# A change to a kernel

A Trainium2 kernel in Tile for eight cores. Each change is traced through the code before it is run; then its result is given, and at the end why.

## The inputs

From the reference program:

~~~python
kernel_name = 'mk_prb_d1_jaxref_r8_ba71ea'
~~~

The reference program's inputs, by name, type and shape, before any split over the cores:

~~~text
L0_attn_x: bfloat16 [4, 512, 256]
L0_attn_pre_norm_w: bfloat16 [256]
L0_attn_w_a: bfloat16 [256, 256]
L0_attn_w_i: bfloat16 [256, 256]
L0_attn_w_v: bfloat16 [256, 256]
L0_attn_out_proj_w: bfloat16 [256, 256]
L0_attn_decay_bias: bfloat16 [256]
L0_attn_ffn_norm_w: bfloat16 [256]
L0_attn_w_gate_up: bfloat16 [256, 2048]
L0_attn_w_down: bfloat16 [1024, 256]
L0_ffn_w_router: bfloat16 [256, 8]
L0_ffn_w_fc: bfloat16 [8, 256, 256]
L0_ffn_w_proj: bfloat16 [8, 256, 256]
~~~

## The kernel

This version passes the check below.

~~~python
from contextlib import ExitStack
import concourse.bass as bass
import concourse.tile as tile
from concourse import mybir
from concourse.libnrt import PhysicalAddress, get_dma_mask_from_physical, logical_to_physical_core_id
BF = mybir.dt.bfloat16
F32 = mybir.dt.float32
ALU = mybir.AluOpType
ACTF = mybir.ActivationFunctionType
ET = mybir.EngineType
HELD = mybir.DependencyInfo(mybir.DependencyClass.Sync, mybir.DependencyReason.DATA)
def input_shard_spec():
    return {"L0_attn_x": (("core_a", "core_b"), "hbm", None)}
def kernel(tc, ins, outs):
    nc = tc.nc
    out = outs[0]
    x = ins["L0_attn_x"].rearrange("b (t p) c -> p (b t) c", p=128)
    groups = [list(range(8))]
    V, A, G, T = nc.vector, nc.scalar, nc.gpsimd, nc.tensor
    with (
        tc.sbuf_pool(name="w", bufs=1) as wp,
        tc.sbuf_pool(name="s", bufs=1) as sp,
        tc.sbuf_pool(name="r", bufs=8) as rp,
        tc.psum_pool(name="ps", bufs=6) as pp,
        tc.psum_pool(name="acc", bufs=1) as accp,
        ExitStack() as es,
        tc.manual_schedule(engines={ET.PE, ET.DVE, ET.Activation, ET.Pool}),
    ):
        def ps(dt=F32):
            if dt == F32:
                return pp.tile([128, 2, 256], F32, name="ps")
            return pp.tile([128, 4, 256], BF, name="ps")
        def sb(shape, dt, name):
            return sp.tile(shape, dt, name=name)
        x_sb = sb([128, 2, 256], BF, "x_sb")
        nc.sync.dma_start(x_sb[:], x)
        wr = wp.tile([128, 2, 8], BF, name="wr")
        vecs = sb([128, 3, 2], BF, "vecs")
        w_aiv = wp.tile([128, 3, 2, 256], BF, name="w_aiv")
        def ld_vec(n, name):
            with nc.allow_non_contiguous_dma("small vectors"):
                nc.sync.dma_start(vecs[:, n, :], ins[name].rearrange("(k p) -> p k", p=128))
        with nc.allow_non_contiguous_dma("small vectors"):
            nc.scalar.dma_start(vecs[:, 0, :], ins["L0_attn_pre_norm_w"].rearrange("(k p) -> p k", p=128))
            nc.scalar.dma_start(wr[:], ins["L0_ffn_w_router"].rearrange("(k p) e -> p k e", p=128))
        for j, n in ((0, "L0_attn_w_a"), (1, "L0_attn_w_i"), (2, "L0_attn_w_v")):
            if j == 1:
                ld_vec(1, "L0_attn_decay_bias")
            nc.sync.dma_start(w_aiv[:, j, :, :], ins[n].rearrange("(k p) d -> p k d", p=128))
        wfc = [wp.tile([128, 2, 2, 256], BF, name=f"wfc{q}") for q in range(4)]
        wpj = [wp.tile([128, 2, 2, 256], BF, name=f"wpj{q}") for q in range(4)]
        wo = wp.tile([128, 2, 256], BF, name="wo")
        wgu = [wp.tile([128, 2, 2, 512], BF, name=f"wgu{h}") for h in range(2)]
        wd = wp.tile([128, 8, 256], BF, name="wd")
        def ld_fc(q):
            nc.sync.dma_start(wfc[q][:], ins["L0_ffn_w_fc"][2 * q : 2 * q + 2].rearrange("e (k p) d -> p e k d", p=128))
        def ld_pj(q):
            return nc.sync.dma_start(wpj[q][:], ins["L0_ffn_w_proj"][2 * q : 2 * q + 2].rearrange("e (k p) d -> p e k d", p=128))
        ld_fc(0); ld_fc(1); ld_fc(2); ld_pj(0); ld_fc(3)
        nc.sync.dma_start(wo[:], ins["L0_attn_out_proj_w"].rearrange("(k p) d -> p k d", p=128))
        ld_pj(1)
        ld_vec(2, "L0_attn_ffn_norm_w")
        gu = ins["L0_attn_w_gate_up"].rearrange("(k p) (g h c) -> p k g h c", p=128, g=2, h=2)
        def ld_gu(h, after=None):
            for k in range(2):
                for g in range(2):
                    ld = nc.sync.dma_start(wgu[h][:, k, g], gu[:, k, g, h, :])
                    if after is not None:
                        tc.add_manual_dep(ld.ins, after.ins.name, HELD)
        ld_gu(0)
        states = sb([128, 8, 2], F32, "states")
        every = [sb([128, 7, 256], BF, f"every{t}") for t in range(2)]
        cc = es.enter_context(tc.collective(replica_groups=groups, shared_outs=[states[:], every[0][:], every[1][:]], sems=3))
        dm = sb([128, 512], BF, "dm")
        V.memset(dm[:], 0.0)
        tiny = sb([128, 8], F32, "tiny")
        V.memset(tiny[:], 0.5)
        ones = sb([128, 128], BF, "ones")
        G.memset(ones[:], 1.0)
        ident = sb([128, 128], BF, "ident")
        G.affine_select(out=ident[:], in_=ones[:], compare_op=ALU.is_equal, fill=0.0, base=0, pattern=[[-1, 128]], channel_multiplier=1)
        eps5 = sb([128, 1], F32, "eps5")
        G.memset(eps5[:], 1e-5)
        eps11 = sb([128, 1], F32, "eps11")
        G.memset(eps11[:], 1e-11)
        eps6 = sb([128, 1], F32, "eps6")
        G.memset(eps6[:], 1e-6)
        onef = sb([128, 1], F32, "onef")
        G.memset(onef[:], 1.0)
        d1 = sb([128, 512], F32, "d1")
        G.memset(d1[:], 0.0)
        qx = sb([128, 2, 4], F32, "qx")
        G.memset(qx[:], 1e-10)
        pick = sb([128, 16], F32, "pick")
        G.memset(pick[:], 0.0)
        vf = sb([128, 3, 2], F32, "vf")
        A.activation(tiny[:, 0:1], tiny[:, 1:2], ACTF.Sqrt)
        def dummy(n, cols=512):
            p = ps()
            for _ in range(n):
                T.matmul(p[:].rearrange("p m n -> p (m n)")[:, 0:cols], dm[:, 0:128], dm[:, 0:cols], start=True, stop=True)
        dummy(5)
        pid = G.partition_id()
        idx = nc.s_assert_within(G.snap(pid + 8 - 9 * (pid % 2)), 0, 14)
        G.memset(pick[:, bass.ds(idx, 1)], 1.0)
        tk = [slice(0, 128), slice(128, 256)]
        mv = sb([128, 2, 2], F32, "mv")
        sts = [sb([128, 6], F32, f"st{t}") for t in range(2)]
        for t in range(2):
            V.bn_stats(sts[t][:], x_sb[:, t, :])
        for t in range(2):
            V.bn_aggr(mv[:, t, :], sts[t][:])
        sd = sb([128, 2, 2], F32, "sd")
        rg = sb([128, 2, 2], F32, "rg")
        def transposes(src, pt=None, ts=range(2)):
            pt = ps(BF) if pt is None else pt
            for t in ts:
                for k in range(2):
                    T.transpose(pt[:, k, t * 128 : t * 128 + 128], src[:, t, k * 128 : k * 128 + 128], ident[:])
            return pt
        ptx = transposes(x_sb)
        xT = sb([128, 2, 256], BF, "xT")
        dummy(2)
        V.tensor_copy(xT[:], ptx[:, 0:2, :])
        A.activation(sd[:, 1, :], mv[:, :, 1], ACTF.Sqrt, bias=eps11[:], scale=1.0 + 1e-6)
        A.activation(sd[:, 0, :], mv[:, :, 1], ACTF.Sqrt, bias=eps5[:])
        A.activation(tiny[:, 2:3], tiny[:, 1:2], ACTF.Sigmoid)
        nmean = sb([128, 2], F32, "nmean")
        G.tensor_copy(vf[:, 0], vecs[:, 0])
        w_s = wp.tile([128, 3, 2, 256], BF, name="w_s")
        G.tensor_copy(vf[:, 1], vecs[:, 1])
        for j, k in ((0, 0), (0, 1), (2, 0)):
            G.tensor_scalar(w_s[:, j, k], w_aiv[:, j, k], vf[:, 0, k : k + 1], None, ALU.mult)
        A.activation(w_s[:, 2, 1], w_aiv[:, 2, 1], ACTF.Copy, scale=vf[:, 0, 1:2])
        V.tensor_scalar(nmean[:], mv[:, :, 0], -1.0, None, ALU.mult)
        V.reciprocal(rg[:, 1, :], sd[:, 1, :])
        hb = sb([128, 2, 256], BF, "hb")
        dg = sb([128, 2, 128], BF, "dg")
        for t in range(2):
            V.tensor_scalar(hb[:, t, :], x_sb[:, t, :], mv[:, t, 0:1], rg[:, 1, t : t + 1], ALU.subtract, ALU.mult)
        pth = [ps(BF) for _ in range(2)]
        for t in range(2):
            for k in range(2):
                T.transpose(pth[k][:, 0, tk[t]], hb[:, t, k * 128 : k * 128 + 128], ident[:])
        pl = ps()[:].rearrange("p m n -> p (m n)")
        for t in range(2):
            for k in range(2):
                T.matmul(pl[:, 8 * t : 8 * t + 8], xT[:, k, t * 128 : t * 128 + 128], wr[:, k, :], start=(k == 0), stop=(k == 1))
        for k in range(2):
            T.matmul(pl[:, 16:24], ones[:], wr[:, k, :], start=(k == 0), stop=(k == 1))
        hT = sb([128, 2, 256], BF, "hT")
        V.reciprocal(rg[:, 0, :], sd[:, 0, :])
        for k in range(2):
            V.tensor_scalar(w_s[:, 1, k], w_aiv[:, 1, k], vf[:, 0, k : k + 1], None, ALU.mult)
        for k in range(2):
            V.tensor_copy(hT[:, k, :], pth[k][:, 0, :])
        g1 = sb([128, 2], F32, "g1")
        lr = sb([128, 8], F32, "lr")
        V.tensor_copy(lr[:], pl[:, 16:24])
        V.tensor_mul(g1[:], rg[:, 0, :], sd[:, 1, :])
        lg = sb([128, 2, 8], F32, "lg")
        top = sb([128, 2, 8], F32, "top")
        ge = sb([128, 2, 2, 8], F32, "ge")
        dv = sb([128, 2], F32, "dv")
        w12 = sb([128, 2, 2], F32, "w12")
        wt = sb([128, 2, 8], BF, "wt")
        g2 = sb([128, 2], F32, "g2")
        for t in range(2):
            V.scalar_tensor_tensor(lg[:, t], lr[:], nmean[:, t : t + 1], pl[:, 8 * t : 8 * t + 8], ALU.mult, ALU.add)
        for t in range(2):
            V.max(top[:, t, :], lg[:, t, :])
        V.tensor_sub(dv[:], top[:, :, 0], top[:, :, 1])
        V.tensor_mul(dv[:], dv[:], rg[:, 0, :])
        def proj(j):
            p = ps()
            for m in range(2):
                for k in range(2):
                    T.matmul(p[:, m, :], w_s[:, j, k, m * 128 : m * 128 + 128], hT[:, k, :], start=(k == 0), stop=(k == 1))
            return p
        ac = sb([128, 512], F32, "ac")
        a = sb([128, 512], F32, "a")
        sq = sb([128, 512], F32, "sq")
        cp = sb([128, 512], F32, "cp")
        d1v = d1[:].rearrange("p (c q) -> p c q", q=64)[:, :, 0]
        av = a[:].rearrange("p (c q) -> p c q", q=64)[:, :, 0]
        msl = [slice(0, 256), slice(256, 512)]
        pa = [ps() for _ in range(2)]
        for m in range(2):
            for k in range(2):
                T.matmul(pa[m][:, 0, :], w_s[:, 0, k, m * 128 : m * 128 + 128], hT[:, k, :], start=(k == 0), stop=(k == 1))
            A.activation(a[:, msl[m]], pa[m][:, 0, :], ACTF.Sigmoid, bias=vf[:, 1, m : m + 1])
            G.tensor_scalar(d1v[:, 4 * m : 4 * m + 4], av[:, 4 * m : 4 * m + 4], 1e-10, 1e10, ALU.max, ALU.mult)
            V.tensor_scalar(ac[:, msl[m]], a[:, msl[m]], 1e-10, 1.0, ALU.max, ALU.min)
            if m == 0:
                V.tensor_scalar(dg[:, 0, :], ident[:], g1[:, 0:1], None, ALU.mult)
            if m == 1:
                for j in range(2):
                    V.tensor_tensor(ge[:, j], lg[:], top[:, :, j : j + 1].to_broadcast([128, 2, 8]), ALU.is_ge)
            V.tensor_tensor_scan(cp[:, msl[m]], ac[:, msl[m]], d1[:, msl[m]], 0.0, ALU.mult, ALU.max)
        pi = proj(1)
        pv = proj(2)
        ig = sb([128, 512], F32, "ig")
        A.activation(ig[:], pi[:].rearrange("p m n -> p (m n)"), ACTF.Sigmoid)
        G.tensor_mul(g2[:], g1[:], g1[:])
        for m in range(2):
            G.tensor_mul(sq[:, msl[m]], a[:, msl[m]], a[:, msl[m]])
        for j in range(2):
            A.activation(w12[:, j], dv[:], ACTF.Sigmoid, scale=1.0 - 2.0 * j)
        G.tensor_sub(ge[:, 1], ge[:, 1], ge[:, 0])
        G.tensor_mul(w12[:], w12[:], g2[:].unsqueeze(1).to_broadcast([128, 2, 2]))
        for j in range(2):
            G.tensor_mul(ge[:, j], ge[:, j], w12[:, j, :].unsqueeze(2).to_broadcast([128, 2, 8]))
        G.tensor_add(wt[:], ge[:, 0], ge[:, 1])
        r = [None] * 8
        phs = [None] * 8
        pws = [None] * 4
        rw = [None] * 8
        hw = [None] * 8
        wB = [None] * 4
        acc = [accp.tile([128, 256], F32, name=f"acc{t}") for t in range(2)]
        def fc(e):
            q, j = divmod(e, 2)
            ph = ps()
            for m in range(2):
                for k in range(2):
                    T.matmul(ph[:, m, :], wfc[q][:, j, k, m * 128 : m * 128 + 128], hT[:, k, :], start=(k == 0), stop=(k == 1))
            phs[e] = ph
        def relu(e):
            r[e] = rp.tile([128, 2, 256], BF, name="r")
            A.activation(r[e][:], phs[e][:], ACTF.Relu)
        def wb(q):
            pw = ps()
            for e in range(2):
                for t in range(2):
                    T.matmul(pw[:, e, t * 128 : t * 128 + 128], wt[:, t, 2 * q + e : 2 * q + e + 1].to_broadcast([128, 128]), ident[:], start=True, stop=True)
            pws[q] = pw
        def wcopy(q):
            wB[q] = sb([128, 2, 256], BF, f"wB{q}")
            A.copy(wB[q][:], pws[q][:])
        def rmul(e, eng):
            q, j = divmod(e, 2)
            rw[e] = rp.tile([128, 2, 256], BF, name="rw")
            eng.tensor_mul(rw[e][:], r[e][:], wB[q][:, j, :].unsqueeze(1).to_broadcast([128, 2, 256]))
        def hmul(e):
            hw[e] = rp.tile([128, 2, 256], BF, name="hw")
            V.tensor_mul(hw[e][:], rw[e][:], r[e][:])
        def pj(e, ts=range(2)):
            q, j = divmod(e, 2)
            for t in ts:
                for k in range(2):
                    T.matmul(acc[t][:], hw[e][:, k, t * 128 : t * 128 + 128], wpj[q][:, j, k, :], start=(e == 0 and k == 0), stop=False, skip_group_check=True)
        fc(0); relu(0)
        fc(1); fc(2); fc(3); fc(4)
        wb(0)
        iv = sb([128, 512], F32, "iv")
        w1 = sb([128, 512], F32, "w1")
        u2 = sb([128, 512], F32, "u2")
        s = sb([128, 512], F32, "s")
        yl = sb([128, 2, 256], BF, "yl")
        mine = sb([128, 2], F32, "mine")
        for m in range(2):
            V.tensor_mul(iv[:, msl[m]], ig[:, msl[m]], pv[:, m, :])
        for m in range(2):
            V.scalar_tensor_tensor(w1[:, msl[m]], cp[:, msl[m]], 1.0, iv[:, msl[m]], ALU.min, ALU.mult)
        A.activation(s[:, msl[0]], sq[:, msl[0]], ACTF.Sqrt, bias=onef[:], scale=-1.0)
        A.activation(s[:, msl[1]], sq[:, msl[1]], ACTF.Sqrt, bias=onef[:], scale=-1.0)
        V.tensor_scalar(dg[:, 1, :], ident[:], g1[:, 1:2], None, ALU.mult)
        for m in range(2):
            V.scalar_tensor_tensor(u2[:, msl[m]], s[:, msl[m]], 1e-4, w1[:, msl[m]], ALU.max, ALU.mult)
        for m in range(2):
            V.tensor_tensor_scan(yl[:, m, :], ac[:, msl[m]], u2[:, msl[m]], 0.0, ALU.mult, ALU.add)
        sent = V.tensor_copy(mine[:], yl[:, :, 255])
        relu(1); wcopy(0); relu(2)
        wb(1); wcopy(1)
        relu(3); relu(4)
        cpe = cp[:].rearrange("p (m j q) -> p m j q", m=2, q=64)
        tot = sb([128, 2, 4], F32, "tot")
        G.tensor_scalar(tot[:], cpe[:, :, :, 63], 1e-10, None, ALU.mult)
        for j in range(1, 4):
            G.tensor_mul(qx[:, :, j], qx[:, :, j - 1], tot[:, :, j - 1])
        P = sb([128, 2, 256], BF, "P")
        for m in range(2):
            G.tensor_mul(P[:, m, :].rearrange("p (j q) -> p j q", q=64), cpe[:, m], qx[:, m, :].unsqueeze(2).to_broadcast([128, 4, 64]))
        inc = cc.remote_dma_broadcast_einops(states[:], mine[:], remote_sem=cc.sems[2], repeat="R p f -> S p R f")
        cc.wait_inc(cc.sems[2], inc, acquire=[states[:]])
        tc.add_manual_dep(ld_pj(2).ins, sent.ins.name, HELD)
        ld_gu(1, sent)
        tc.add_manual_dep(ld_pj(3).ins, sent.ins.name, HELD)
        for q in range(2):
            ld = nc.sync.dma_start(wd[:, 4 * q : 4 * q + 4], ins["L0_attn_w_down"][512 * q : 512 * q + 512].rearrange("(k p) d -> p k d", p=128))
            tc.add_manual_dep(ld.ins, sent.ins.name, HELD)
        po = [ps() for _ in range(2)]
        def out_proj(t, y, start):
            for k in range(2):
                T.matmul(po[t][:, 0, :], y[:, k, tk[t]], wo[:, k, :], start=(start and k == 0), stop=(not start and k == 1), skip_group_check=True)
        wb(2); fc(5)
        for t in range(2):
            out_proj(t, yl, True)
        wcopy(2); relu(5)
        fc(6); wb(3)
        for t in range(2):
            T.matmul(po[t][:, 0, :], dg[:, t, :], hb[:, t, :], start=False, stop=False, skip_group_check=True)
        rmul(0, V)
        hmul(0)
        rmul(2, G); rmul(3, G); rmul(4, G)
        s_in = sb([128, 2], F32, "s_in")
        jk = sb([128, 2, 8], F32, "jk")
        yc = sb([128, 2, 256], BF, "yc")
        for m in range(2):
            V.scalar_tensor_tensor(jk[:, m], states[:, :, m], 1.0, pick[:, 0:8], ALU.mult, ALU.mult, accum_out=s_in[:, m : m + 1])
        h2 = sb([128, 2, 256], BF, "h2")
        h2T = sb([128, 2, 256], BF, "h2T")
        ssq = sb([128, 2], F32, "ssq")
        junk = sb([128, 2, 256], BF, "junk")
        r2 = sb([128, 2], F32, "r2")
        for m in range(2):
            V.tensor_scalar(yc[:, m], P[:, m], s_in[:, m : m + 1], None, ALU.mult)
        for t in range(2):
            out_proj(t, yc, False)
        for t in range(2):
            A.activation(junk[:, t, :], po[t][:, 0, :], ACTF.Square, accum_out=ssq[:, t : t + 1])
            A.activation(ssq[:, t : t + 1], ssq[:, t : t + 1], ACTF.Sqrt, bias=eps6[:], scale=1.0 / 256)
        rmul(1, V)
        hmul(1)
        hmul(2)
        pj(0); pj(1); pj(2)
        wcopy(3)
        def trans2(t):
            return transposes(h2, ps(BF), (t,))
        def scale2(t, p):
            V.tensor_tensor(h2T[:, :, tk[t]], p[:, 0:2, tk[t]], vf[:, 2, :].unsqueeze(2).to_broadcast([128, 2, 128]), ALU.mult)
        V.reciprocal(r2[:, 0:1], ssq[:, 0:1])
        V.tensor_copy(vf[:, 2], vecs[:, 2])
        V.tensor_scalar(h2[:, 0, :], po[0][:, 0, :], r2[:, 0:1], None, ALU.mult)
        p0 = trans2(0)
        V.reciprocal(r2[:, 1:2], ssq[:, 1:2])
        A.activation(h2[:, 1, :], po[1][:, 0, :], ACTF.Copy, scale=r2[:, 1:2])
        hmul(3)
        scale2(0, p0)
        relu(6)
        pj(3)
        hmul(4)
        A.activation(tiny[:, 4:5], tiny[:, 1:2], ACTF.Silu)
        acts = [[None] * 2 for _ in range(2)]
        ups = [[None] * 2 for _ in range(2)]
        def gate_up(t, h, mid=None):
            pg, pu = ps(), ps()
            for g, p in ((0, pg), (1, pu)):
                p = p[:].rearrange("p m n -> p (m n)")
                for f in range(4):
                    for k in range(2):
                        T.matmul(p[:, f * 128 : f * 128 + 128], wgu[h][:, k, g, f * 128 : f * 128 + 128], h2T[:, k, tk[t]], start=(k == 0), stop=(k == 1))
            if mid is not None:
                mid()
            sl_ = rp.tile([128, 512], BF, name="silu")
            A.activation(sl_[:], pg[:].rearrange("p m n -> p (m n)"), ACTF.Silu)
            acts[t][h] = sb([128, 512], BF, f"act{t}{h}")
            ups[t][h] = (sl_, pu)
        def act(t, h):
            sl_, pu = ups[t][h]
            V.tensor_mul(acts[t][h][:], sl_[:], pu[:].rearrange("p m n -> p (m n)"))
        def down(t, fs=range(8)):
            for f in fs:
                T.matmul(acc[t][:], acts[t][f // 4][:, (f % 4) * 128 : (f % 4) * 128 + 128], wd[:, f, :], start=False, stop=(f == 7), skip_group_check=True)
        fin = [sb([128, 256], BF, f"fin{t}") for t in range(2)]
        def finish(t):
            V.tensor_add(fin[t][:], acc[t][:], xfs[t][:])
        xfs = [sb([128, 256], F32, f"xf{t}") for t in range(2)]
        def xf_add(t):
            V.tensor_add(xfs[t][:], po[t][:, 0, :], x_sb[:, t, :])
        gate_up(0, 0, lambda: scale2(1, trans2(1)))
        rmul(5, G); rmul(6, G)
        xf_add(0); xf_add(1)
        fc(7); relu(7)
        pj(4)
        hmul(5)
        act(0, 0)
        gate_up(0, 1)
        pj(5)
        hmul(6)
        act(0, 1)
        gate_up(1, 0)
        rmul(7, V)
        hmul(7)
        pj(6)
        act(1, 0)
        gate_up(1, 1)
        act(1, 1)
        pj(7, (0,))
        down(0)
        finish(0)
        pj(7, (1,))
        down(1)
        finish(1)
        outv = out.rearrange("b (h t p) c -> p t (b h) c", h=2, t=2)
        recv = cc.sems
        for arm in tc.SwitchCoreId([ET.Pool, ET.SP], n=128):
            rank = arm.logical % 8
            phys = [logical_to_physical_core_id(arm.logical - rank + r, arm.node_id_4) for r in range(8)]
            masks = [get_dma_mask_from_physical(p, phys[0]) for p in phys]
            if rank == 0:
                cc.wait_entry_barrier(synchronizes=[every[0][:], every[1][:]])
                for t in range(2):
                    nc.sync.dma_start(outv[:, t, 0], fin[t][:])
                    cc.wait_inc(recv[t], sum(m.bit_count() for m in masks[1:]), acquire=[every[t][:]])
                    nc.sync.dma_start(outv[:, t, 1:8], every[t][:])
            else:
                pa = PhysicalAddress.from_phys(phys[0], node_id=arm.node_id_4)
                for t in range(2):
                    cc.remote_dma(every[t][:, rank - 1, :], fin[t][:], remote_sem=recv[t], pid=pa.pnc, routing_id=pa.rid, dma_engine_mask=masks[rank])
~~~

## The check

Each version is built for the chip and then run in the instruction-level simulator with its race detector on. The run must end, and the outputs must be finite and agree with the reference within bounds. A version can fail by a data race, a semaphore race, a deadlock, NaN or inf, wrong values, a read of memory that it has not written, or a refusal by the build. The simulator fills memory that was never written with NaN and refuses most reads of bytes that still belong to an earlier tile. Tile gives a tile its slot at its first write; tiles of one tag take their slots in the order in which the code first writes them, while other ready work may be reordered; a deadlock over slots is found when the kernel is built.

## Change 1, to the kernel above

~~~diff
--- before.py
+++ after.py
@@ -122,18 +122,20 @@
         xT = sb([128, 2, 256], BF, "xT")
         dummy(2)
         V.tensor_copy(xT[:], ptx[:, 0:2, :])
-        A.activation(sd[:, 1, :], mv[:, :, 1], ACTF.Sqrt, bias=eps11[:], scale=1.0 + 1e-6)
+        for t in range(2):
+            A.activation(sd[:, 1, t : t + 1], mv[:, t, 1:2], ACTF.Sqrt, bias=eps11[:], scale=1.0 + 1e-6)
         A.activation(sd[:, 0, :], mv[:, :, 1], ACTF.Sqrt, bias=eps5[:])
         A.activation(tiny[:, 2:3], tiny[:, 1:2], ACTF.Sigmoid)
         nmean = sb([128, 2], F32, "nmean")
         G.tensor_copy(vf[:, 0], vecs[:, 0])
         w_s = wp.tile([128, 3, 2, 256], BF, name="w_s")
-        G.tensor_copy(vf[:, 1], vecs[:, 1])
         for j, k in ((0, 0), (0, 1), (2, 0)):
             G.tensor_scalar(w_s[:, j, k], w_aiv[:, j, k], vf[:, 0, k : k + 1], None, ALU.mult)
+            if j == 0 and k == 0:
+                G.tensor_copy(vf[:, 1], vecs[:, 1])
         A.activation(w_s[:, 2, 1], w_aiv[:, 2, 1], ACTF.Copy, scale=vf[:, 0, 1:2])
-        V.tensor_scalar(nmean[:], mv[:, :, 0], -1.0, None, ALU.mult)
-        V.reciprocal(rg[:, 1, :], sd[:, 1, :])
+        for t in range(2):
+            V.reciprocal(rg[:, 1, t : t + 1], sd[:, 1, t : t + 1])
         hb = sb([128, 2, 256], BF, "hb")
         dg = sb([128, 2, 128], BF, "dg")
         for t in range(2):
@@ -150,10 +152,11 @@
             T.matmul(pl[:, 16:24], ones[:], wr[:, k, :], start=(k == 0), stop=(k == 1))
         hT = sb([128, 2, 256], BF, "hT")
         V.reciprocal(rg[:, 0, :], sd[:, 0, :])
-        for k in range(2):
-            V.tensor_scalar(w_s[:, 1, k], w_aiv[:, 1, k], vf[:, 0, k : k + 1], None, ALU.mult)
+        V.tensor_scalar(nmean[:], mv[:, :, 0], -1.0, None, ALU.mult)
+        V.tensor_scalar(w_s[:, 1, 0], w_aiv[:, 1, 0], vf[:, 0, 0:1], None, ALU.mult)
         for k in range(2):
             V.tensor_copy(hT[:, k, :], pth[k][:, 0, :])
+        V.tensor_scalar(w_s[:, 1, 1], w_aiv[:, 1, 1], vf[:, 0, 1:2], None, ALU.mult)
         g1 = sb([128, 2], F32, "g1")
         lr = sb([128, 8], F32, "lr")
         V.tensor_copy(lr[:], pl[:, 16:24])
@@ -171,52 +174,12 @@
             V.max(top[:, t, :], lg[:, t, :])
         V.tensor_sub(dv[:], top[:, :, 0], top[:, :, 1])
         V.tensor_mul(dv[:], dv[:], rg[:, 0, :])
-        def proj(j):
-            p = ps()
-            for m in range(2):
-                for k in range(2):
-                    T.matmul(p[:, m, :], w_s[:, j, k, m * 128 : m * 128 + 128], hT[:, k, :], start=(k == 0), stop=(k == 1))
-            return p
-        ac = sb([128, 512], F32, "ac")
-        a = sb([128, 512], F32, "a")
-        sq = sb([128, 512], F32, "sq")
-        cp = sb([128, 512], F32, "cp")
-        d1v = d1[:].rearrange("p (c q) -> p c q", q=64)[:, :, 0]
-        av = a[:].rearrange("p (c q) -> p c q", q=64)[:, :, 0]
-        msl = [slice(0, 256), slice(256, 512)]
-        pa = [ps() for _ in range(2)]
-        for m in range(2):
-            for k in range(2):
-                T.matmul(pa[m][:, 0, :], w_s[:, 0, k, m * 128 : m * 128 + 128], hT[:, k, :], start=(k == 0), stop=(k == 1))
-            A.activation(a[:, msl[m]], pa[m][:, 0, :], ACTF.Sigmoid, bias=vf[:, 1, m : m + 1])
-            G.tensor_scalar(d1v[:, 4 * m : 4 * m + 4], av[:, 4 * m : 4 * m + 4], 1e-10, 1e10, ALU.max, ALU.mult)
-            V.tensor_scalar(ac[:, msl[m]], a[:, msl[m]], 1e-10, 1.0, ALU.max, ALU.min)
-            if m == 0:
-                V.tensor_scalar(dg[:, 0, :], ident[:], g1[:, 0:1], None, ALU.mult)
-            if m == 1:
-                for j in range(2):
-                    V.tensor_tensor(ge[:, j], lg[:], top[:, :, j : j + 1].to_broadcast([128, 2, 8]), ALU.is_ge)
-            V.tensor_tensor_scan(cp[:, msl[m]], ac[:, msl[m]], d1[:, msl[m]], 0.0, ALU.mult, ALU.max)
-        pi = proj(1)
-        pv = proj(2)
-        ig = sb([128, 512], F32, "ig")
-        A.activation(ig[:], pi[:].rearrange("p m n -> p (m n)"), ACTF.Sigmoid)
-        G.tensor_mul(g2[:], g1[:], g1[:])
-        for m in range(2):
-            G.tensor_mul(sq[:, msl[m]], a[:, msl[m]], a[:, msl[m]])
-        for j in range(2):
-            A.activation(w12[:, j], dv[:], ACTF.Sigmoid, scale=1.0 - 2.0 * j)
-        G.tensor_sub(ge[:, 1], ge[:, 1], ge[:, 0])
-        G.tensor_mul(w12[:], w12[:], g2[:].unsqueeze(1).to_broadcast([128, 2, 2]))
-        for j in range(2):
-            G.tensor_mul(ge[:, j], ge[:, j], w12[:, j, :].unsqueeze(2).to_broadcast([128, 2, 8]))
-        G.tensor_add(wt[:], ge[:, 0], ge[:, 1])
         r = [None] * 8
         phs = [None] * 8
         pws = [None] * 4
         rw = [None] * 8
         hw = [None] * 8
-        wB = [None] * 4
+        wB = [None] * 2
         acc = [accp.tile([128, 256], F32, name=f"acc{t}") for t in range(2)]
         def fc(e):
             q, j = divmod(e, 2)
@@ -240,7 +203,7 @@
         def rmul(e, eng):
             q, j = divmod(e, 2)
             rw[e] = rp.tile([128, 2, 256], BF, name="rw")
-            eng.tensor_mul(rw[e][:], r[e][:], wB[q][:, j, :].unsqueeze(1).to_broadcast([128, 2, 256]))
+            eng.tensor_mul(rw[e][:], r[e][:], (wB[q][:, j, :] if q < 2 else wB47[:, 2 * q - 4 + j, :]).unsqueeze(1).to_broadcast([128, 2, 256]))
         def hmul(e):
             hw[e] = rp.tile([128, 2, 256], BF, name="hw")
             V.tensor_mul(hw[e][:], rw[e][:], r[e][:])
@@ -249,9 +212,56 @@
             for t in ts:
                 for k in range(2):
                     T.matmul(acc[t][:], hw[e][:, k, t * 128 : t * 128 + 128], wpj[q][:, j, k, :], start=(e == 0 and k == 0), stop=False, skip_group_check=True)
-        fc(0); relu(0)
+        def proj(j):
+            p = ps()
+            for m in range(2):
+                for k in range(2):
+                    T.matmul(p[:, m, :], w_s[:, j, k, m * 128 : m * 128 + 128], hT[:, k, :], start=(k == 0), stop=(k == 1))
+            return p
+        ac = sb([128, 512], F32, "ac")
+        a = sb([128, 512], F32, "a")
+        sq = sb([128, 512], F32, "sq")
+        cp = sb([128, 512], F32, "cp")
+        d1v = d1[:].rearrange("p (c q) -> p c q", q=64)[:, :, 0]
+        av = a[:].rearrange("p (c q) -> p c q", q=64)[:, :, 0]
+        msl = [slice(0, 256), slice(256, 512)]
+        pa = [ps() for _ in range(2)]
+        for m in range(2):
+            for k in range(2):
+                T.matmul(pa[m][:, 0, :], w_s[:, 0, k, m * 128 : m * 128 + 128], hT[:, k, :], start=(k == 0), stop=(k == 1))
+            A.activation(a[:, msl[m]], pa[m][:, 0, :], ACTF.Sigmoid, bias=vf[:, 1, m : m + 1])
+            G.tensor_scalar(d1v[:, 4 * m : 4 * m + 4], av[:, 4 * m : 4 * m + 4], 1e-10, 1e10, ALU.max, ALU.mult)
+            V.tensor_scalar(ac[:, msl[m]], a[:, msl[m]], 1e-10, 1.0, ALU.max, ALU.min)
+            if m == 0:
+                V.tensor_scalar(dg[:, 0, :], ident[:], g1[:, 0:1], None, ALU.mult)
+            if m == 1:
+                for j in range(2):
+                    V.tensor_tensor(ge[:, j], lg[:], top[:, :, j : j + 1].to_broadcast([128, 2, 8]), ALU.is_ge)
+            V.tensor_tensor_scan(cp[:, msl[m]], ac[:, msl[m]], d1[:, msl[m]], 0.0, ALU.mult, ALU.max)
+        pi = proj(1)
+        fc(0)
+        pv = proj(2)
+        ig = sb([128, 512], F32, "ig")
+        A.activation(ig[:], pi[:].rearrange("p m n -> p (m n)"), ACTF.Sigmoid)
+        G.tensor_mul(g2[:], g1[:], g1[:])
+        G.tensor_mul(sq[:, msl[0]], a[:, msl[0]], a[:, msl[0]])
+        for j in range(2):
+            A.activation(w12[:, j], dv[:], ACTF.Sigmoid, scale=1.0 - 2.0 * j)
+        G.tensor_sub(ge[:, 1], ge[:, 1], ge[:, 0])
+        G.tensor_mul(w12[:], w12[:], g2[:].unsqueeze(1).to_broadcast([128, 2, 2]))
+        for j in range(2):
+            G.tensor_mul(ge[:, j], ge[:, j], w12[:, j, :].unsqueeze(2).to_broadcast([128, 2, 8]))
+        G.tensor_add(wt[:], ge[:, 0], ge[:, 1])
+        G.tensor_mul(sq[:, msl[1]], a[:, msl[1]], a[:, msl[1]])
+        relu(0)
         fc(1); fc(2); fc(3); fc(4)
-        wb(0)
+        pT = ps()
+        for t in range(2):
+            T.matmul(pT[0:4, 0, tk[t]], wt[:, t, 4:8], ident[:], start=True, stop=True)
+        wb(0); wb(1)
+        wT = sb([4, 256], BF, "wT")
+        wD = nc.dram_tensor("wD", [4, 256], BF)
+        wB47 = sb([128, 4, 256], BF, "wB47")
         iv = sb([128, 512], F32, "iv")
         w1 = sb([128, 512], F32, "w1")
         u2 = sb([128, 512], F32, "u2")
@@ -263,15 +273,17 @@
         for m in range(2):
             V.scalar_tensor_tensor(w1[:, msl[m]], cp[:, msl[m]], 1.0, iv[:, msl[m]], ALU.min, ALU.mult)
         A.activation(s[:, msl[0]], sq[:, msl[0]], ACTF.Sqrt, bias=onef[:], scale=-1.0)
+        A.copy(wT[:], pT[0:4, 0, :])
+        nc.sync.dma_start(wD[:, :], wT[:])
+        nc.sync.dma_start(wB47[:].rearrange("p e n -> p (e n)"), wD[:, :].rearrange("e n -> (e n)").unsqueeze(0).to_broadcast([128, 1024]))
         A.activation(s[:, msl[1]], sq[:, msl[1]], ACTF.Sqrt, bias=onef[:], scale=-1.0)
-        V.tensor_scalar(dg[:, 1, :], ident[:], g1[:, 1:2], None, ALU.mult)
         for m in range(2):
             V.scalar_tensor_tensor(u2[:, msl[m]], s[:, msl[m]], 1e-4, w1[:, msl[m]], ALU.max, ALU.mult)
-        for m in range(2):
+            if m == 1:
+                V.tensor_scalar(dg[:, 1, :], ident[:], g1[:, 1:2], None, ALU.mult)
             V.tensor_tensor_scan(yl[:, m, :], ac[:, msl[m]], u2[:, msl[m]], 0.0, ALU.mult, ALU.add)
         sent = V.tensor_copy(mine[:], yl[:, :, 255])
-        relu(1); wcopy(0); relu(2)
-        wb(1); wcopy(1)
+        relu(1); wcopy(0); relu(2); wcopy(1)
         relu(3); relu(4)
         cpe = cp[:].rearrange("p (m j q) -> p m j q", m=2, q=64)
         tot = sb([128, 2, 4], F32, "tot")
@@ -293,11 +305,11 @@
         def out_proj(t, y, start):
             for k in range(2):
                 T.matmul(po[t][:, 0, :], y[:, k, tk[t]], wo[:, k, :], start=(start and k == 0), stop=(not start and k == 1), skip_group_check=True)
-        wb(2); fc(5)
+        fc(5)
         for t in range(2):
             out_proj(t, yl, True)
-        wcopy(2); relu(5)
-        fc(6); wb(3)
+        relu(5)
+        fc(6)
         for t in range(2):
             T.matmul(po[t][:, 0, :], dg[:, t, :], hb[:, t, :], start=False, stop=False, skip_group_check=True)
         rmul(0, V)
@@ -324,7 +336,6 @@
         hmul(1)
         hmul(2)
         pj(0); pj(1); pj(2)
-        wcopy(3)
         def trans2(t):
             return transposes(h2, ps(BF), (t,))
         def scale2(t, p):
@@ -384,9 +395,9 @@
         hmul(7)
         pj(6)
         act(1, 0)
+        pj(7, (0,))
         gate_up(1, 1)
         act(1, 1)
-        pj(7, (0,))
         down(0)
         finish(0)
         pj(7, (1,))
@@ -402,6 +413,7 @@
                 cc.wait_entry_barrier(synchronizes=[every[0][:], every[1][:]])
                 for t in range(2):
                     nc.sync.dma_start(outv[:, t, 0], fin[t][:])
+                for t in range(2):
                     cc.wait_inc(recv[t], sum(m.bit_count() for m in masks[1:]), acquire=[every[t][:]])
                     nc.sync.dma_start(outv[:, t, 1:8], every[t][:])
             else:
~~~

### Trace

1. Hunks, in order.
 - The `sd[:, 1]` Sqrt is split per `t`, `vf[:, 1]` moves behind the first `w_s` write, the reciprocal is split and `nmean` moves.
 - `w_s[:, 1, k]` is split around the `hT` copies.
 - The projection block moves below the helper definitions. `fc(0)` goes between `proj(1)` and `proj(2)`, and `sq[:, msl[1]]` behind `wt`.
 - `wB` shrinks to 2 and `rmul` reads `wB47` for q of 2 and 3.
 - New: `pT` (tag `ps`), `wT` [4, 256], DRAM `wD` [4, 256], `wB47` [128, 4, 256] and two sync DMAs.
 - `wb(1)` comes earlier. `wb(2)`, `wb(3)`, `wcopy(2)` and `wcopy(3)` go.
 - `dg[:, 1]` moves between the second `u2` and its scan.
 - `pj(7, (0,))` moves before `gate_up(1, 1)`. Rank 0 sends both own rows before its waits.

2. Split statistics. For t=0, `sd[:, 1, 0:1]` reads `mv[:, 0, 1:2]`, shape [128, 1]; t=1 does likewise. Each reciprocal reads the column just written, and `hb[:, t]` reads `rg[:, 1, t : t + 1]`. `nmean` is now written after `rg[:, 0]`, still before `lg` reads it. `vf[:, 1]` is written on Pool before the Sigmoid that uses it as bias. These are tile accesses with a writer ahead of each reader.

3. Does `w_s[:, 1, 1]` after the `hT` copies come late for `proj(1)`? The matmul reads both tiles, and neither Vector write waits on `proj(1)`. `proj(1)` merely waits longer.

4. PSUM slots: six for `ps`, plus one bank each for `acc0` and `acc1`, eight in all. First writes on TensorE run: dummy, ptx, dummy, pth0, pth1, pl, pa0, pa1, pi, fc0, pv, fc1, fc2, fc3, fc4, pT, wb0, wb1, fc5, po0, po1, fc6.
 - At fc4, pv, fc0, fc1, fc2 and fc3 may be live; with fc4 that makes six. pi must be free, and `A.activation(ig...)` frees it with no later TensorE input.
 - pT needs one more slot, which `relu(0)` gives. On ScalarE it stands behind `ig` and the two `w12` Sigmoids, which need only `dv`.
 - wb0 needs pv or pT gone; the `iv` multiplies need `ig` and `pv`.
 - wb1 needs fc1 gone. `relu(1)` stands behind `s0`, `A.copy(wT...)` and `s1`. The copy needs pT, already issued; `s1` needs `sq[:, msl[1]]`, behind `wt` on Pool, and `wt` needs nothing from wb1.
 - fc5 needs `relu(2)`, behind `wcopy(0)`, whose wb0 is earlier. po0 and po1 have `relu(3)` and `relu(4)`, behind `wcopy(1)`, whose wb1 is earlier.
 No cycle appears.

5. Later slots. At `trans2(1)` inside `gate_up(0, 0)`, po0, po1, fc6, pg and pu are live, five tiles. p0 was released by `scale2(0, p0)`, which `gate_up` itself needed. A sixth slot remains. fc7 then has a released slot because `relu(6)` precedes the Silu. The following gate pairs are freed by `act` and Silu as they go.

6. The new transpose. For t=0 the stationary operand is `wt[:, 0, 4:8]`, [128, 4], and the moving one is `ident`, [128, 128]. The output is `pT[0:4, 0, 0:128]`, [4, 128], with element (m, n) equal to `wt[n, 0, 4+m]`. t=1 fills columns 128 to 255. The second `start=True` clears has_written bits in the bank but, as the Trainium skill's PSUM page states, not data, so the first half stays. `A.copy(wT[:], pT[0:4, 0, :])` reads 4 by 256 written floats and writes bf16 to SBUF, which ScalarE may do.

7. Indices of `wB47`. e=4 gives q=2, j=0, index 0; e=5 gives 1; e=6 gives 0 from q=3 plus 2, so 2; e=7 gives 3. These match columns 4 to 7 of `wt`. Only `wcopy(0)` and `wcopy(1)` fill the two-entry `wB`. The name `wB47` is bound before the first `rmul` call.

8. Shapes of the DMAs. `wD[:, :]` is [4, 256] against `wT[:]`. The second destination is [128, 1024], and the source is 1024 contiguous elements repeated over 128 partitions; a source may repeat. Both are bf16, so no cast on the sync queue. Legal.

9. What orders the two DMAs?
 `nc.sync.dma_start(wD[:, :], wT[:])`
 `nc.sync.dma_start(wB47[:]..., wD[:, :]...)`
 The first writes all 2048 bytes of `wD`; the second reads all of them. Both sit on the sync queue. The Trainium skill's DMA page says that two DMAs on one queue or engine are not ordered write against read: the later may see stale data unless the issuer waits on the first one's completion semaphore. The 4-row write uses 4 engines, and the 128-row read 16, so most reading engines hold none of the writes.

10. Who puts that wait in? Tile derives dependencies from the access history of tiles. `wT` and `wB47` are tiles, so `A.copy` to the first DMA and the second DMA to `rmul(4, G)` are covered. `wD` comes from `nc.dram_tensor`, not from a pool's `tile()`. The two DMAs share no tile: one names `wT` and the other `wB47`. Nor is there a `tc.add_manual_dep` between them, although the neighbouring loads carry one with `HELD`. So no printed line orders the read after the write. The second DMA has no tile input at all, so it could even be issued before `wT` exists.

11. Could something else impose the order? The sync queue is absent from `manual_schedule`'s engine set, and queue order would not suffice anyway. `wB47` is written once, so it has no earlier reader to wait for. Whether the builder also tracks raw DRAM tensors by name is not in the printed lines; that is the one reservation.

12. Remaining places. `dg[:, 1]` is written before the TensorE read after `out_proj`. `pj(7, (0,))` needs `hw[7]`, made by `hmul(7)` ahead of `act(1, 0)`; accumulation into `acc0` stays before `down(0)` with f=7 stop. On rank 0, sending `fin[1]` before waiting `recv[0]` blocks no peer, since peers send without waiting on rank 0's output, and `recv[0]` and `recv[1]` are distinct semaphores.

13. Weighing. The slot order, shapes and indices hold. The one access without a closing line is the read of `wD` behind its write, with no semaphore wait shown. If unordered and the write is issued first, the race detector would meet it before any stale or NaN value travels on through `rw[4]`. The forecast is a data race in DRAM, with doubt resting on whether raw DRAM tensors are tracked.

Verdict before the run: it fails with a data race (chance of passing: 41 in 100).

### Result

The version passed the check.

## Why change 1 passed

A near version deadlocked:

~~~text
concourse.bass_interp.DeadlockException: Deadlock detected!
Tile ps_364 (needed by I-365, InstMatmult from kernel.py::261) is waiting for a slot of tag 'ps' (without tag= or offset=, a tile's tag is its name) of pool 'ps' (bufs=6); all of that tag's slots are held by ps_334, ps_339, ps_344, ps_349, ps_354, ps_359.
If the tiles on a line above must be live at the same time, raise bufs= for their tag or give some of them another tag.
Core 0, ins I-366, InstMatmult from kernel.py::261 deadlocked waiting for instruction I-365, InstMatmult from kernel.py::261 to start in instruction I-366
[cut]
~~~

From that version to this one:

~~~diff
--- before.py
+++ after.py
@@ -256,8 +256,8 @@
         relu(0)
         fc(1); fc(2); fc(3); fc(4)
+        pT = ps()
+        for t in range(2):
+            T.matmul(pT[0:4, 0, tk[t]], wt[:, t, 4:8], ident[:], start=True, stop=True)
         wb(0); wb(1)
-        pT = ps()
-        for t in range(2):
-            T.matmul(pT[0:4, 0, tk[t]], wt[:, t, 4:8], ident[:], start=True, stop=True)
         wT = sb([4, 256], BF, "wT")
         wD = nc.dram_tensor("wD", [4, 256], BF)
~~~

The easiest place to break is the new `pT`, one more tile competing for the six slots of tag `ps`. Tile's rule is that a tile takes its slot at its first write; the message names the waiting instruction, `I-365`. A slot is released only after all accessors of its tile, for the tiles counted here its readers last.

In this version `pT = ps()` and its two matmuls stand before `wb(0); wb(1)`. The six tiles first written before it are `fc(0)`, `pv` and `fc(1)` to `fc(4)`. `relu(0)` and the `iv` multiplies give two slots back, enough for `pT` and `wb(0)`. `wb(1)` needs one more, which `A.copy(wT[:], pT[0:4, 0, :])` gives by releasing `pT`; that copy's input is already issued, and `relu(1)` stands behind it on ScalarE.

In the near version the six tiles before `pT` are `fc(1)` to `fc(4)`, `wb(0)` and `wb(1)`. These fit the six listed holders; the spacing of five fits one tile plus four matmuls. `ps_364` is then `pT`, with `I-365` and `I-366` its two matmuls. It waits for `relu(1)`, which waits behind the copy of `pT`: a cycle.

The `wD` write and read ended race-free and finite in the simulator, so likely Tile orders accesses to this DRAM tensor too. Its emitted wait is not printed.

The trace in hindsight. Step 10 went wrong where it passed from "So no printed line orders the read after the write." to "it could even be issued before `wT` exists." It assumed that a tensor from `nc.dram_tensor` lies outside dependency tracking because it is not a pool tile. The absence of a printed wait proves nothing here, since no ordinary tile access in this kernel prints one either. Step 11 named that very reservation, yet step 13 still made it the forecast.

What the code does show is that both DMAs name the same `wD`, write first and read second, under a framework that generates the semaphores itself. Step 9's point holds for the chip: queue order alone would not be enough, as the Trainium skill's DMA page states.

Step 4 closed the real risk, including that the copy needs `pT`, "already issued". Its "wb1 needs fc1 gone" is too strict, because the copy gives back the slot of `pT` before `relu(1)` runs, and the releases it names for fc5, po0 and po1 are later than needed for the same reason; its finding of no cycle stands. It did not try the reverse order, where the same count fails. On recount no cycle appears in steps 4 and 5.

To carry over. When a change adds a PSUM tile to a full tag under a manual schedule, list the tiles first written before it and check that each release it needs does not stand, on its in-order engine, behind a reader of the new tile. For a DRAM round trip, treat a missing printed wait as an open question about Tile's tracking, not as a race.
